# A change to a kernel

A Trainium2 kernel in raw Bass. Each change is traced through the code before it is run; then its result is given, and at the end why.

## The inputs

From the reference program:

~~~python
kernel_name = 'mk_conv_seq_d2_conv_nchw64_r2_2a6a9c'
~~~

The reference program's inputs, by name, type and shape:

~~~text
x: float32 [8, 32, 128, 128]
L0_conv_conv_w: float32 [72, 32]
L0_conv_bn_gamma: float32 [72]
L0_conv_bn_beta: float32 [72]
L0_conv_bn_mean: float32 [72]
L0_conv_bn_var: float32 [72]
L0_conv_lamb_l: float32 [32]
L0_conv_lamb_h: float32 [32]
L0_conv_inside_all: float32 [32, 1, 1]
L1_conv_w1: float32 [32, 32, 20, 20]
~~~

## The kernel

This version passes the check below. Parts that the changes do not touch are left out, as marked.

~~~python
from contextlib import ExitStack
import numpy as np
import concourse.bass as bass
from concourse import mybir
N, C, H = 8, 32, 128
MODES = 20
GROUPS, TAPS = 8, 9
J, Q, S = 4, 3, 2
PHI = 6
B10 = 10
SLOTS = 16
KINDS = 32
FRQ = S * PHI
PLANE = FRQ * B10
NINT, NCOL, NROW = 2 * PLANE, 2 * FRQ * 8, S * 2 * 4 * B10
NCOEF = NINT + NCOL + NROW
NT = TAPS + 2
NTG = GROUPS * TAPS
NLOG = NTG + 2
TERMS = 6
BLURRED = 5
NCOLS = N + N - BLURRED
GRP = PHI * B10
HALF = 33
NW = 2 * HALF
NF = MODES + 1
TRIPLES = 12
BPAD = 32
REACH = 4
O_TW = 0
O_LH = O_TW + 2 * NW
O_TURN = O_LH + 3 * H
O_BT = O_TURN + S * Q * C
NINV = O_BT + N * N
O_ONE = 0
# ... lines 36 to 38 left out
O_SEL = O_M3 + C
NTAP = O_SEL + 128
P_L, P_H, P_IN = 0, C, 2 * C
P_GAMMA = 3 * C
P_BETA, P_MEAN, P_VAR = P_GAMMA + 1, P_GAMMA + 2, P_GAMMA + 3
NPAR = P_GAMMA + 4
# ... lines 45 to 47 left out
def column(s, b):
    return b if s == 0 else (MODES - b) % MODES
# ... lines 50 to 55 left out
def blur_matrix(n):
    k = gaussian()
    m = np.zeros((n, n))
    for o in range(n):
        for i in range(2 * REACH + 1):
            m[o, min(max(o + i - REACH, 0), n - 1)] += k[i]
    return m
# ... lines 63 to 70 left out
        for at in (0, 14):
# ... lines 72 to 96 left out
    for cl in range(4):
# ... lines 98 to 176 left out
def hartley_conv_kernel(nc, x, lt_in, t2_in, coef_in, basis_in, inv_in, tap_in, params, conv_wt, mix_w, out):
    fp32 = mybir.dt.float32
    ALU = mybir.AluOpType
    ACT = mybir.ActivationFunctionType
    AX = mybir.AxisListType
    HC = C // 2
    def view(ap, *dims):
        return bass.AP(tensor=ap.tensor, offset=ap.offset, ap=[ap.ap[0], *[list(d) for d in dims]])
    ctx = ExitStack()
    with ctx:
        def sb(name, shape):
            return ctx.enter_context(nc.sbuf_tensor(name, shape, fp32))
        def sem(name):
            return ctx.enter_context(nc.semaphore(name))
        RING = 3
# ... lines 192 to 198 left out
        par = sb("par", [NLOG, NPAR])
        conv_sb = sb("conv_sb", [C, NTG])
        w_sb = sb("w_sb", [128, S * GRP, C])
# ... lines 202 to 215 left out
        xht = sb("xht", [128, 2, PLANE])
        spread = sb("spread", [128, N, PLANE])
        acc = sb("acc", [128, N, PLANE])
        eo = sb("eo", [128, GRP, 3, N])
        eo_raw = sb("eo_raw", [128, N - BLURRED, GRP, 3])
        idle = sb("idle", [128, 256])
        mixin = sb("mixin", [128, GRP, 3, 4, NCOLS])
        mixed = sb("mixed", [Q * C, 2, S, 2, NCOLS, BPAD])
        modes = sb("modes", [128, 2, (HC + 2) * NF + 1])
        cols = sb("cols", [128, 2, TRIPLES, NW])
        rows = sb("rows", [128, 2, C // 2, 2, H])
        ps = ctx.enter_context(nc.psum_tensor("ps", [128, 8, 512], fp32))
        lt_here, t2_here, taps_here, coef_here, inv_here = map(
            sem, ("lt_here", "t2_here", "taps_here", "coef_here", "inv_here"))
# ... lines 230 to 233 left out
        logit_done, tanh_done, taps_done, sel_done, kb_done, coef_done = map(
            sem, ("logit_done", "tanh_done", "taps_done", "sel_done", "kb_done", "coef_done"))
        row_coef_done, row_step, row_done, col_step, terms_done, xht_done = map(
            sem, ("row_coef_done", "row_step", "row_done", "col_step", "terms_done", "xht_done"))
        spread_done, acc_done, eo_done, raw_done, raw_step = map(
            sem, ("spread_done", "acc_done", "eo_done", "raw_done", "raw_step"))
        zeroed, placed_act, placed_dve, mix_done, mixed_act, mixed_dve, shares_done = map(
            sem, ("zeroed", "placed_act", "placed_dve", "mix_done", "mixed_act", "mixed_dve", "shares_done"))
        gaps_zero, turned, modes_act, modes_dve, t_done, cols_act, cols_dve = map(
            sem, ("gaps_zero", "turned", "modes_act", "modes_dve", "t_done", "cols_act", "cols_dve"))
        f_done, rows_act, rows_dve = map(sem, ("f_done", "rows_act", "rows_dve"))
        out_done = [sem(f"out_done{i}") for i in range(2)]
        B_S2, B_COEF = 4, 6
        LOGIT, SELECT, QFN = 16, 16, 256
        B_TURN, B_T, B_F, B_MIX = 1, 3, (5, 6, 7), 4
        def inv(offset, *dims):
            return view(k_inv[:, offset:offset + 1], *dims)
        block = ctx.enter_context(nc.Block())
        CHUNKS = [(s, r, 6 if s == 0 else 5) for s in range(3) for r in range(2)]
        PLACED = (1, 1, 2, 2, 3, 3)
        ROUND = 3
        SHARES = {n: sum(1 for m in range(BLURRED, N) if blur_matrix(N)[n, m]) for n in range(N)}
        def shares_until(n):
            return sum(SHARES[i] for i in range(n + 1))
        @block.sync
        def _(sp):
            by_pair = x.rearrange("n (k g) h w -> n k (g h w)", g=2).rearrange("n k (q e) -> n q k e", e=2 * H)
            def load(n, hs):
                u = n % RING
                if n >= RING:
                    sp.wait_ge(s1_done, (n - RING) * 2 + hs + 1)
                for m in range(2):
                    k = slice(8 * m + 4 * hs, 8 * m + 4 * hs + 4)
                    sp.dma_start(x_ring[:, u, k, :, :].rearrange("q k r w -> q k (r w)"),
                                 by_pair[n, :, k, :]).then_inc(x_here[u][hs], 16)
            sp.dma_start(k_lt[:, :], lt_in).then_inc(lt_here, 16)
            load(0, 0)
            load(0, 1)
            sp.dma_start(k_t2[:, :, :, :].rearrange("p a s k -> p (a s k)"), t2_in).then_inc(t2_here, 16)
            load(1, 0)
            sp.dma_start(par[:, :], params).then_inc(taps_here, 16)
            sp.dma_start(conv_sb[:, :], conv_wt).then_inc(taps_here, 16)
            sp.dma_start(k_tap[:, :], tap_in).then_inc(taps_here, 16)
            load(1, 1)
            for quad in range(4):
                sp.dma_start(k_coef[32 * quad:32 * quad + NT, :], coef_in[quad]).then_inc(coef_here, 16)
            sp.dma_start(k_basis[:, :, :].rearrange("p f m -> p (f m)"), basis_in).then_inc(coef_here, 16)
            load(2, 0)
            load(2, 1)
            sp.dma_start(k_inv[:, :], inv_in).then_inc(inv_here, 16)
            part = S * GRP // 2
            for n in range(3, N):
                for hs in range(2):
                    load(n, hs)
                if n in (4, 5):
                    cut = slice((n - 4) * part, (n - 3) * part)
                    sp.dma_start(w_sb[:, cut, :], mix_w[:, cut, :]).then_inc(weights_here[n - 4], 16)
            out_pair = out.rearrange("n (k g) h w -> n k (g h w)", g=2).rearrange("n k (q e) -> n q k e", e=2 * H)
            for n in range(N):
                u = n % 2
                for s in range(3):
                    sp.wait_ge(rows_act, n * ROUND + PLACED[2 * s])
                    sp.wait_ge(rows_dve, n * ROUND + PLACED[2 * s])
                    sp.dma_start(out_pair[n, :, s:HC:3, :],
                                 rows[:, u, s:HC:3, :, :].rearrange("q k r w -> q k (r w)")
                                 ).then_inc(out_done[u], 16)
            for u in range(2):
                sp.wait_ge(out_done[u], 48 * (N // 2))
        @block.tensor
        def _(pe):
            mm = nc.tensor.matmul
            def keep_busy(count):
                for _ in range(count):
                    mm(ps[:, 0, 0:256], idle[:, 0:128], idle[:, :], start=True, stop=True)
            def stage1(n, hs, r):
                u = n % RING
                if r == 0:
                    pe.wait_ge(x_here[u][hs], 32 * (n // RING) + 32)
                    if n >= 1:
                        pe.wait_ge(y_done, 2 * n - 1 + hs)
                for m in range(2):
                    for g in range(2):
                        k = 8 * m + 4 * hs
                        last = mm(ps[64 * m:64 * m + 64, 2 * hs + g, :], k_lt[64 * g:64 * g + 64, 64 * r:64 * r + 64],
                                  x_ring[64 * g:64 * g + 64, u, k:k + 4, r, :], start=(r == 0), stop=(r == 1))
                if r == 1:
                    last.then_inc(s1_done, 1)
# ... lines 321 to 338 left out
            def logits(n):
                if n == 0:
                    pe.wait_ge(taps_here, 48)
                pe.wait_ge(d_done, n + 1)
                mm(ps[0:NTG, B_S2, LOGIT:LOGIT + 1], conv_sb[:, :], data[0:C, n % 2, 2, 0:1],
                   start=True, stop=True).then_inc(logit_done, 1)
            def select(n):
                pe.wait_ge(taps_done, n + 1)
                mm(view(ps[:, B_S2 + 1, SELECT:SELECT + 1], (32, 2), (1, HC)), k_tap[:, O_SEL:], taps_by_c[:, :],
                   start=True, stop=True).then_inc(sel_done, 1)
            def coefficients(n):
                if n == 0:
                    pe.wait_ge(coef_here, 80)
                pe.wait_ge(kb_done, n + 1)
                if n >= 1:
                    pe.wait_ge(terms_done, n)
                    pe.wait_ge(row_coef_done, n)
                for cl in range(4):
                    mm(ps[32 * cl:32 * cl + 32, B_COEF, 0:NINT], kb[32 * cl:32 * cl + NT, :],
                       k_coef[32 * cl:32 * cl + NT, 0:NINT], start=True, stop=True)
                for cl in range(4):
                    r = 32 * (cl ^ 1)
                    last = mm(ps[32 * cl:32 * cl + 32, B_COEF + 1, 0:NCOL + NROW], kb[r:r + NT, :],
                              k_coef[r:r + NT, NINT:], start=True, stop=True)
                last.then_inc(coef_done, 1)
            pe.wait_ge(idle_ready, 1)
            keep_busy(4)
# ... lines 366 to 373 left out
                if n >= 1:
                    stage2(n - 1)
                stage1(n, 1, 0)
                stage1(n, 1, 1)
                if n >= 1:
                    logits(n - 1)
            keep_busy(2)
            select(N - 2)
            stage2(N - 1)
            coefficients(N - 2)
            logits(N - 1)
            keep_busy(4)
            select(N - 1)
            keep_busy(2)
            coefficients(N - 1)
            keep_busy(8)
            pe.wait_ge(inv_here, 16)
            pe.wait_ge(terms_done, N)
            keep_busy(4)
            for half in weights_here:
                pe.wait_ge(half, 16)
            pe.wait_ge(zeroed, 2)
            pe.wait_ge(placed_act, 4)
            pe.wait_ge(placed_dve, 3)
            for hi in range(2):
                for bh in range(2):
                    for b in range(5 * bh, 5 * bh + 5):
                        for q in range(Q):
                            at = (b % 5) * 8 * NCOLS
                            grp = (hi * Q + q) * B10 + b
                            for s in range(S):
                                last = mm(ps[q * C:(q + 1) * C, B_MIX + 2 * hi + bh, at:at + 8 * NCOLS],
                                          w_sb[:, s * GRP + grp, :], mixin[:, grp, 1 - s:3 - s, :, :],
                                          start=(s == 0), stop=(s == 1))
                    last.then_inc(mix_done, 1)
            def turn(n):
                if n >= 2:
                    pe.wait_ge(modes_act, n - 1)
                    pe.wait_ge(modes_dve, n - 1)
                if SHARES[n]:
                    pe.wait_ge(shares_done, shares_until(n))
                for s in range(S):
                    for j in range(J):
                        here = [q for q in range(Q) if (Q * j + q <= MODES // 2 if s == 0
                                                        else 0 < Q * j + q < MODES // 2)]
                        a = Q * j + here[0] if s == 0 else MODES - (Q * j + here[-1])
                        first = here[0] if s == 0 else Q - 1 - here[-1]
                        size = len(here) * HC
                        for quad in range(4):
                            slot = a + quad % 2
                            at = O_TURN + (s * Q + first) * C + quad // 2 * HC
                            last = mm(ps[32 * quad:32 * quad + 32, B_TURN + n % 2, slot * HC:slot * HC + size],
                                      mixed[:, j % 2, s, j // 2, n, :],
                                      view(k_inv[0:Q * C, at:at + 1], (C, len(here)), (1, HC)),
                                      start=True, stop=True)
                last.then_inc(turned, 1)
            def await_modes(n):
                pe.wait_ge(modes_act, n + 1)
                pe.wait_ge(modes_dve, n + 1)
                if n >= 1:
                    pe.wait_ge(cols_act, n)
                    pe.wait_ge(cols_dve, n)
            def to_columns(n, u):
                for t in range(TRIPLES // 2):
                    first = 3 * t * NF
                    for half in range(2):
                        part = slice(64 * half, 64 * half + 64)
                        for kind in range(2):
                            at = O_TW + kind * NW
                            last = mm(ps[64 * kind:64 * kind + 64, B_T + half, t * NW:(t + 1) * NW],
                                      modes[part, u, first:first + 64], k_inv[part, at:at + NW],
                                      start=True, stop=True)
                        if t == TRIPLES // 2 - 1:
                            last.then_inc(t_done, 1)
            def to_rows(n, u, part, next_columns=False):
                if part == 0:
                    pe.wait_ge(cols_act, n + 1)
                    pe.wait_ge(cols_dve, n + 1)
                for k in range(3 * part, 3 * part + 3):
                    s, r, nt = CHUNKS[k]
                    if k >= 3:
                        pe.wait_ge(rows_dve if k % 2 == 0 else rows_act, n * ROUND + PLACED[k - 3])
                    elif n >= 1:
                        pe.wait_ge(rows_dve if k % 2 == 0 else rows_act, (n - 1) * ROUND + PLACED[k + 3])
                    if k == 2 and next_columns:
                        await_modes(n + 1)
                    for g in range(2):
                        last = mm(ps[64 * g:64 * g + 64, B_F[k % 3], 0:nt * NW],
                                  inv(O_LH + s * H + r * H // 2, (1, H // 2)),
                                  cols[:, u, 6 * g:6 * g + nt, :], start=True, stop=True)
                    last.then_inc(f_done, 1)
            pe.wait_ge(gaps_zero, 1)
            pe.wait_ge(mixed_dve, 2)
            pe.wait_ge(mixed_act, 2)
            turn(0)
            keep_busy(2)
            await_modes(0)
            to_columns(0, 0)
            turn(1)
            for n in range(N):
                to_rows(n, n % 2, 0, next_columns=n + 1 < N)
                if n + 1 < N:
                    to_columns(n + 1, (n + 1) % 2)
                if n + 2 < N:
                    turn(n + 2)
                to_rows(n, n % 2, 1)
        def place_modes(copy, half, n):
            part = slice(64 * half, 64 * half + 64)
            return copy(view(modes[part, n % 2, 0:1], (NF, HC), (1, NF)),
                        view(ps[part, B_TURN + n % 2, 0:1], (1, HC), (HC, NF)))
        def place_rows(copy, k, u):
            s, r, nt = CHUNKS[k]
            return copy(view(rows[:, u, s, r, 0:1], (3 * 2 * H, nt), (H - HALF, 2), (1, HALF)),
                        view(ps[:, B_F[k % 3], 0:1], (NW, nt), (HALF, 2), (1, HALF)))
        def unmix(copy, hi, bh):
            for par in range(2):
                at = 5 * bh if par == 0 else MODES - 5 * bh
                step = 1 if par == 0 else -1
                last = copy(view(mixed[:, hi, par, 0, 0, at:at + 1], (BPAD, 2 * NCOLS), (step * B10, 2), (step, 5)),
                            view(ps[0:Q * C, B_MIX + 2 * hi + bh, 4 * NCOLS * par:4 * NCOLS * par + 1],
                                 (1, 2 * NCOLS), (2 * NCOLS, 2), (8 * NCOLS, 5)))
            return last
        def beside(cl):
            return cl % 2 * 2 + cl // 2
        def place_blurred(copy, cl):
            part = slice(C * cl, C * cl + C)
            return copy(view(mixin[part, 0, 0, beside(cl), 0:1], (4 * NCOLS, 3 * GRP), (1, N)),
                        view(eo[part, 0, 0, 0:1], (N, 3 * GRP), (1, N)))
        def place_raw(copy, i, cl):
            part = slice(C * cl, C * cl + C)
            return copy(view(mixin[part, 0, 0, beside(cl), N + i:N + i + 1], (4 * NCOLS, 3 * GRP)),
                        view(eo_raw[part, i, 0, 0:1], (1, 3 * GRP)))
        @block.scalar
        def _(act):
            def spread_taps(n):
                act.wait_ge(logit_done, n + 1)
                act.wait_ge(tanh_done, n + 1)
                nc.scalar.activation(tanh_sb[0:NTG, :], ps[0:NTG, B_S2, LOGIT:LOGIT + 1], ACT.Tanh,
                                     bias=bn[0:NTG, 1:2], scale=bn[0:NTG, 0:1]).then_inc(tanh_done, 1)
                act.wait_ge(tanh_done, n + 2)
                nc.scalar.mul(taps_by_c[:, :], spreads[:, :], tanh_sb[:, 0:1]).then_inc(taps_done, 1)
            def keep_kb(n):
                act.wait_ge(sel_done, n + 1)
                nc.scalar.copy(kb[:, :], view(ps[:, B_S2 + 1, SELECT:SELECT + 1], (32, 2), (1, HC))).then_inc(kb_done, 1)
            def keep_row_coef(n):
                act.wait_ge(coef_done, n + 1)
                if n >= 1:
                    act.wait_ge(row_step, 3 * n - 2)
                nc.scalar.copy(row_coef[:, :], ps[:, B_COEF + 1, NCOL:NCOL + NROW]).then_inc(row_coef_done, 1)
            act.wait_ge(setup, 1)
            nc.scalar.activation(bn[:, 3:4], bn[:, 2:3], ACT.Sqrt).then_inc(root_done, 1)
            nc.scalar.activation(bn[:, 7:8], bn[:, 2:3], ACT.Tanh)
            act.wait_ge(taps_here, 48)
            nc.scalar.copy(tanh_sb[:, :], k_tap[:, O_ONE:O_ONE + 1]).then_inc(tanh_done, 1)
            act.wait_ge(spreads_done, 2)
            for n in range(1, N + 1):
                if n >= 2:
                    keep_kb(n - 2)
                    keep_row_coef(n - 2)
                if n == N:
                    act.wait_ge(eo_done, 3)
                    act.wait_ge(zeroed, 2)
                    place_blurred(nc.scalar.copy, 0)
                spread_taps(n - 1)
            keep_kb(N - 1)
            place_blurred(nc.scalar.copy, 1)
            keep_row_coef(N - 1)
            place_blurred(nc.scalar.copy, 2).then_inc(placed_act, 1)
            for i, classes in enumerate((range(4), range(2), range(2))):
                act.wait_ge(raw_done, 3 * i + 3)
                for cl in classes:
                    last = place_raw(nc.scalar.copy, i, cl)
                last.then_inc(placed_act, 1)
            for i in range(2):
                act.wait_ge(mix_done, 2 * i + 1)
                unmix(nc.scalar.copy, i, 0).then_inc(mixed_act, 1)
            def modes_step(n, u):
                act.wait_ge(turned, n + 1)
                if n >= 2:
                    act.wait_ge(t_done, n * 2 - 2)
                place_modes(nc.scalar.copy, 0, n).then_inc(modes_act, 1)
            def cols_step(n, u):
                act.wait_ge(t_done, n * 2 + 1)
                nc.scalar.copy(cols[:, u, 0:6, :], ps[:, B_T, 0:6 * NW]).then_inc(cols_act, 1)
            def rows_step(n, chunks):
                if n >= 2 and chunks[0] < 3:
                    act.wait_ge(out_done[n % 2], n // 2 * 48)
                for k in chunks:
                    act.wait_ge(f_done, n * 6 + k + 1)
                    place_rows(nc.scalar.copy, k, n % 2).then_inc(rows_act, 1)
            modes_step(0, 0)
            cols_step(0, 0)
            modes_step(1, 1)
            for n in range(N):
                rows_step(n, (0, 2))
                if n + 1 < N:
                    cols_step(n + 1, (n + 1) % 2)
                if n + 2 < N:
                    modes_step(n + 2, n % 2)
                rows_step(n, (4,))
        @block.vector
        def _(dve):
            tt, tr, stt = nc.vector.tensor_tensor, nc.vector.tensor_reduce, nc.vector.scalar_tensor_tensor
            nc.vector.memset(idle[:, :], 0.5).then_inc(idle_ready, 1)
            def setup_taps():
                dve.wait_ge(taps_here, 48)
                nc.vector.tensor_scalar(bn[:, 2:3], par[:, P_VAR:P_VAR + 1], 1e-5, None, ALU.add).then_inc(setup, 1)
                nc.vector.tensor_scalar(gain[:, 0, :], par[:, P_IN:P_IN + C], 1.0, None, ALU.add)
                nc.vector.tensor_scalar(gain[:, 1, :], par[:, P_H:P_H + C], 1.0, None, ALU.add)
                tt(gain[:, 2, :], par[:, P_IN:P_IN + C], par[:, P_L:P_L + C], ALU.mult).then_inc(setup, 1)
                dve.wait_ge(setup, 2)
                tt(gain[:, 3, :], gain[:, 0, :], par[:, P_L:P_L + C], ALU.mult)
                tt(gain[:, 4, :], gain[:, 1, :], k_tap[:, O_M2:O_M3], ALU.mult)
                tt(gain[:, 5, :], gain[:, 2, :], k_tap[:, O_M3:O_SEL], ALU.mult).then_inc(setup, 1)
                dve.wait_ge(setup, 3)
                tt(gain[:, 6, :], gain[:, 3, :], k_tap[:, O_M1:O_M2], ALU.mult)
                tt(gain[:, 7, :], gain[:, 4, :], gain[:, 5, :], ALU.add).then_inc(setup, 1)
                dve.wait_ge(setup, 4)
                tt(spreads[:, :], gain[:, 6, :], gain[:, 7, :], ALU.add).then_inc(spreads_done, 1)
                dve.wait_ge(root_done, 1)
                nc.vector.reciprocal(bn[:, 4:5], bn[:, 3:4]).then_inc(setup, 1)
                dve.wait_ge(setup, 5)
                tt(bn[:, 5:6], bn[:, 4:5], par[:, P_GAMMA:P_GAMMA + 1], ALU.mult).then_inc(setup, 1)
# ... lines 597 to 601 left out
            def turn_rows(n, hs):
                dve.wait_ge(s1_done, 2 * n + hs + 1)
                if n >= 2:
                    dve.wait_ge(s2_done, n - 1)
                nc.vector.transpose(view(y_sb[:, n % 2, 0, 8 * hs, 0:1], (KINDS, 8), (KINDS * HC, 4), (1, 32)),
                                    view(ps[:, 2 * hs, 0:1], (1, 1024))).then_inc(y_done, 1)
            def turn_columns(n):
                dve.wait_ge(s2_done, n + 1)
                if n >= 2:
                    dve.wait_ge(row_step, 3 * (n - 2) + 1)
                nc.vector.transpose(data[:, n % 2, :, :].rearrange("p a k -> p (a k)"),
                                    view(ps[:, B_S2, 0:1], (1, SLOTS), (32, C))).then_inc(d_done, 1)
            def products(n):
                u = n % 2
                dve.wait_ge(coef_done, n + 1)
                coef = lambda bank, at, *dims: view(ps[:, B_COEF + bank, at:at + 1], *dims)
                here = lambda slot, kind, *dims: view(data[:, u, slot, kind:kind + 1], *dims)
                tt(view(terms[:, u, 0, 0:1], (1, 2), (TERMS * B10, FRQ), (TERMS, B10)),
                   here(2, 0, (B10, 2), (KINDS, FRQ), (1, B10)), coef(0, 0, (PLANE, 2), (B10, FRQ), (1, B10)), ALU.mult)
                dve.wait_ge(row_coef_done, n + 1)
                tt(view(col_prod[:, 0, 0:1], (8 * FRQ, 2), (8, FRQ), (1, 4)), here(2, 20, (0, 2), (KINDS, FRQ), (1, 4)),
                   coef(1, 0, (8 * FRQ, 2), (8, FRQ), (1, 4)), ALU.mult)
                tt(view(col_prod[:, 0, 4:5], (8, 2 * FRQ), (2, 2), (1, 2)), here(0, 20, (0, 2 * FRQ), (KINDS, 2), (2, 2)),
                   coef(1, 4, (8, 2 * FRQ), (2, 2), (1, 2)), ALU.mult).then_inc(col_step, 1)
                dve.wait_ge(col_step, 2 * n + 1)
                tr(coef(0, QFN, (1, 2 * FRQ)), col_prod[:, :, :], AX.X, ALU.add).then_inc(col_step, 1)
                dve.wait_ge(col_step, 2 * n + 2)
                tt(view(terms[:, u, 0, 2:3], (1, 2), (TERMS * B10, FRQ), (TERMS, B10)),
                   view(k_basis[:, 0, 0:1], (PLANE, 2), (B10, FRQ), (1, B10)),
                   coef(0, QFN, (FRQ, 2), (1, FRQ), (0, B10)), ALU.mult).then_inc(terms_done, 1)
            def total(n):
                dve.wait_ge(terms_done, n + 1)
                dve.wait_ge(row_done, n + 1)
                if n == 2:
                    dve.wait_ge(acc_done, 1)
                elif 2 < n < BLURRED + 2:
                    dve.wait_ge(spread_done, n - 2)
                elif n >= BLURRED + 2:
                    dve.wait_ge(raw_done, 3 * (n - BLURRED - 1))
                tr(xht[:, n % 2, :], terms[:, n % 2, :, :], AX.X, ALU.add).then_inc(xht_done, 1)
            def raw_planes(n):
                i, u = n - BLURRED, n % 2
                dve.wait_ge(xht_done, n + 1)
                plus, minus = xht[:, u, 0:GRP], xht[:, u, GRP:]
                tt(eo_raw[:, i, :, 0], plus, minus, ALU.subtract).then_inc(raw_done, 1)
                tt(eo_raw[:, i, :, 1], plus, minus, ALU.add).then_inc(raw_done, 1)
                tt(eo_raw[:, i, :, 2], minus, plus, ALU.subtract).then_inc(raw_done, 1)
            def place(i):
                dve.wait_ge(raw_done, 3 * i + 3)
                for cl in (2, 3):
                    last = place_raw(nc.vector.tensor_copy, i, cl)
                last.then_inc(placed_dve, 1)
            turn_rows(0, 0)
            turn_rows(0, 1)
            setup_taps()
            for n in range(1, N):
                turn_rows(n, 0)
                if n >= 2:
                    products(n - 2)
                turn_columns(n - 1)
                if 2 <= n < N - 1:
                    total(n - 2)
                turn_rows(n, 1)
            total(N - 3)
            turn_columns(N - 1)
            products(N - 2)
            total(N - 2)
            dve.wait_ge(eo_done, 3)
            dve.wait_ge(zeroed, 2)
            place_blurred(nc.vector.tensor_copy, 3).then_inc(placed_dve, 1)
            products(N - 1)
            place(1)
            total(N - 1)
            raw_planes(N - 1)
            place(2)
            for quad in range(4):
                slot = NF - 1 if quad % 2 == 0 else 0
                last = nc.vector.memset(view(ps[32 * quad:32 * quad + 32, B_TURN, slot * HC:slot * HC + 1],
                                             (512, 2), (1, HC)), 0.0)
            last.then_inc(gaps_zero, 1)
            for i in range(2):
                dve.wait_ge(mix_done, 2 * i + 2)
                unmix(nc.vector.tensor_copy, i, 1).then_inc(mixed_dve, 1)
            weight = blur_matrix(N)
            def shares(n):
                done = shares_until(n - 1)
                for m in range(BLURRED, N):
                    if weight[n, m]:
                        if done == 0:
                            dve.wait_ge(mixed_act, 2)
                            dve.wait_ge(mixed_dve, 2)
                        if done > shares_until(n - 1):
                            dve.wait_ge(shares_done, done)
                        there = view(mixed[:, 0, 0, 0, n, 0:1], (NCOLS * BPAD, 8), (1, BPAD))
                        more = view(mixed[:, 0, 0, 0, N + m - BLURRED, 0:1], (NCOLS * BPAD, 8), (1, BPAD))
                        stt(there, more, float(weight[n, m]), there,
                            op0=ALU.mult, op1=ALU.add).then_inc(shares_done, 1)
                        done += 1
            def modes_step(n, u):
                dve.wait_ge(turned, n + 1)
                if n >= 2:
                    dve.wait_ge(t_done, n * 2 - 2)
                place_modes(nc.vector.tensor_copy, 1, n).then_inc(modes_dve, 1)
            def cols_step(n, u):
                dve.wait_ge(t_done, n * 2 + 2)
                nc.vector.tensor_copy(cols[:, u, 6:TRIPLES, :],
                                      ps[:, B_T + 1, 0:(TRIPLES - 6) * NW]).then_inc(cols_dve, 1)
            def rows_step(n, chunks):
                if n >= 2 and chunks[0] < 3:
                    dve.wait_ge(out_done[n % 2], n // 2 * 48)
                for k in chunks:
                    dve.wait_ge(f_done, n * 6 + k + 1)
                    place_rows(nc.vector.tensor_copy, k, n % 2).then_inc(rows_dve, 1)
            shares(1)
            modes_step(0, 0)
            cols_step(0, 0)
            modes_step(1, 1)
            shares(2)
            for n in range(N):
                rows_step(n, (1,))
                if n + 1 < N:
                    cols_step(n + 1, (n + 1) % 2)
                if n + 2 < N:
                    modes_step(n + 2, n % 2)
                if n + 3 < N:
                    shares(n + 3)
                rows_step(n, (3, 5))
        @block.gpsimd
        def _(pool):
            tt = nc.gpsimd.tensor_tensor
            nc.gpsimd.memset(mixin[:, :, :, :, :], 0.0)
            nc.gpsimd.memset(mixed[:, :, :, :, :, :], 0.0)
            nc.gpsimd.memset(modes[:, :, :], 0.0).then_inc(zeroed, 1)
            def border_rows(n):
                u = n % 2
                pool.wait_ge(row_coef_done, n + 1)
                if n >= 2:
                    pool.wait_ge(xht_done, n - 1)
                for s in range(S):
                    at = 0 if s == 0 else 14
                    last = tt(view(row_prod[:, s, 0, 0, 0:1], (4 * B10, 2), (2 * B10, 2), (1, 2 * B10)),
                              view(data[:, u, at, 0:1], (0, 2), (KINDS, 2), (1, 2 * B10)),
                              view(row_coef[:, s * 8 * B10:s * 8 * B10 + 1], (4 * B10, 2), (2 * B10, 2), (1, 2 * B10)), ALU.mult)
                last.then_inc(row_step, 1)
                pool.wait_ge(row_step, 3 * n + 1)
                tt(view(row_half[:, 0, 0, 0, 0:1], (2 * B10, 4), (1, 2 * B10)),
                   view(row_prod[:, 0, 0, 0, 0:1], (4 * B10, 4), (1, 2 * B10)),
                   view(row_prod[:, 0, 0, 1, 0:1], (4 * B10, 4), (1, 2 * B10)), ALU.add).then_inc(row_step, 1)
                pool.wait_ge(row_step, 3 * n + 2)
                tt(view(row_fn[:, 0, 0, 0:1], (B10, 4), (1, B10)), view(row_half[:, 0, 0, 0, 0:1], (2 * B10, 4), (1, B10)),
                   view(row_half[:, 0, 0, 1, 0:1], (2 * B10, 4), (1, B10)), ALU.add).then_inc(row_step, 1)
                pool.wait_ge(row_step, 3 * n + 3)
                for s in range(S):
                    last = tt(view(terms[:, u, s * GRP, 4:5], (1, 2), (TERMS * B10, PHI), (TERMS, B10)),
                              view(k_basis[:, 2, s * GRP:s * GRP + 1], (PLANE, 2), (B10, PHI), (1, B10)),
                              view(row_fn[:, s, 0, 0:1], (B10, 2), (0, PHI), (1, B10)), ALU.mult)
                last.then_inc(row_done, 1)
            def blur(n):
                lo, hi = max(n - REACH, 0), min(n + REACH, N - 1) + 1
# ... lines 761 to 763 left out
                if n == 0:
                    pool.wait_ge(inv_here, 16)
                    tt(acc[:, lo:hi, :], src, weight, ALU.mult).then_inc(acc_done, 1)
                    return
                pool.wait_ge(acc_done, n)
                tt(spread[:, lo:hi, :], src, weight, ALU.mult).then_inc(spread_done, 1)
                pool.wait_ge(spread_done, n)
                tt(acc[:, lo:hi, :], acc[:, lo:hi, :], spread[:, lo:hi, :], ALU.add).then_inc(acc_done, 1)
            def planes():
                pool.wait_ge(acc_done, BLURRED)
                plus = view(acc[:, 0, 0:1], (PLANE, N), (1, GRP))
                minus = view(acc[:, 0, GRP:GRP + 1], (PLANE, N), (1, GRP))
                for plane, (a, b, op) in enumerate(((plus, minus, ALU.subtract), (plus, minus, ALU.add),
                                                    (minus, plus, ALU.subtract))):
                    tt(view(eo[:, 0, plane, 0:1], (1, N), (3 * N, GRP)), a, b, op).then_inc(eo_done, 1)
            def raw_planes(n):
                i, u = n - BLURRED, n % 2
                pool.wait_ge(xht_done, n + 1)
                plus, minus = xht[:, u, 0:GRP], xht[:, u, GRP:]
                tt(eo_raw[:, i, :, 0], plus, minus, ALU.subtract).then_inc(raw_done, 1)
                tt(eo_raw[:, i, :, 1], plus, minus, ALU.add).then_inc(raw_done, 1)
                tt(eo_raw[:, i, :, 2], minus, plus, ALU.subtract).then_inc(raw_done, 1)
            nc.gpsimd.memset(acc[:, REACH + 1:, :], 0.0)
            for n in range(N):
                border_rows(n)
                if n == 0:
                    nc.gpsimd.memset(rows[:, :, :, :, :], 0.0).then_inc(zeroed, 1)
                if n == BLURRED:
                    planes()
                if n < BLURRED:
                    blur(n)
                if BLURRED <= n < N - 1:
                    raw_planes(n)
def kernel(**inputs):
    import concourse.bacc as bacc
    from concourse.bass_utils import run_bass_kernel_spmd
    lt, t2, coef, basis = forward_tables()
    order = np.array([channel(p) for p in range(C)])
# ... lines 802 to 834 left out
    args = [nc.dram_tensor(k, a.shape, mybir.dt.from_np(a.dtype), kind="ExternalInput").ap()
            for k, a in arrays.items()]
    out = nc.dram_tensor("out", (N, C, H, H), mybir.dt.float32, kind="ExternalOutput").ap()
# ... lines 838 to 841 left out
~~~

## The check

Each version is built for the chip and then run in the instruction-level simulator with its race detector on. The run must end, and the outputs must be finite and agree with the reference within bounds. A version can fail by a data race, a semaphore race, a deadlock, NaN or inf, wrong values, a read of memory that it has not written, or a refusal by the build. The simulator fills memory that was never written with NaN and refuses most reads of bytes that still belong to an earlier tile.

## Change 1, to the kernel above

~~~diff
--- before.py
+++ after.py
@@ -19,7 +19,8 @@
 NLOG = NTG + 2
 TERMS = 6
 BLURRED = 5
-NCOLS = N + N - BLURRED
+FIRST = N + 1
+LATE = N - BLURRED - 1
 GRP = PHI * B10
 HALF = 33
 NW = 2 * HALF
@@ -219,8 +220,10 @@
         eo = sb("eo", [128, GRP, 3, N])
         eo_raw = sb("eo_raw", [128, N - BLURRED, GRP, 3])
         idle = sb("idle", [128, 256])
-        mixin = sb("mixin", [128, GRP, 3, 4, NCOLS])
-        mixed = sb("mixed", [Q * C, 2, S, 2, NCOLS, BPAD])
+        mixin = sb("mixin", [128, GRP, 3, 4, FIRST])
+        mixin_late = sb("mixin_late", [128, GRP, 3, 4, LATE])
+        mixed = sb("mixed", [Q * C, 2, S, 2, FIRST, BPAD])
+        mixed_late = sb("mixed_late", [Q * C, 2, S, 2, LATE, BPAD])
         modes = sb("modes", [128, 2, (HC + 2) * NF + 1])
         cols = sb("cols", [128, 2, TRIPLES, NW])
         rows = sb("rows", [128, 2, C // 2, 2, H])
@@ -237,15 +240,17 @@
             sem, ("row_coef_done", "row_step", "row_done", "col_step", "terms_done", "xht_done"))
         spread_done, acc_done, eo_done, raw_done, raw_step = map(
             sem, ("spread_done", "acc_done", "eo_done", "raw_done", "raw_step"))
-        zeroed, placed_act, placed_dve, mix_done, mixed_act, mixed_dve, shares_done = map(
-            sem, ("zeroed", "placed_act", "placed_dve", "mix_done", "mixed_act", "mixed_dve", "shares_done"))
+        zeroed, placed_act, placed_dve, late_act, late_dve = map(
+            sem, ("zeroed", "placed_act", "placed_dve", "late_act", "late_dve"))
+        mix_done, mixed_act, late_mix_done, late_mixed, shares_done = map(
+            sem, ("mix_done", "mixed_act", "late_mix_done", "late_mixed", "shares_done"))
         gaps_zero, turned, modes_act, modes_dve, t_done, cols_act, cols_dve = map(
             sem, ("gaps_zero", "turned", "modes_act", "modes_dve", "t_done", "cols_act", "cols_dve"))
         f_done, rows_act, rows_dve = map(sem, ("f_done", "rows_act", "rows_dve"))
         out_done = [sem(f"out_done{i}") for i in range(2)]
         B_S2, B_COEF = 4, 6
         LOGIT, SELECT, QFN = 16, 16, 256
-        B_TURN, B_T, B_F, B_MIX = 1, 3, (5, 6, 7), 4
+        B_TURN, B_T, B_F, B_MIX, B_LATE = 4, 1, (3, 6, 7), 0, 0
         def inv(offset, *dims):
             return view(k_inv[:, offset:offset + 1], *dims)
         block = ctx.enter_context(nc.Block())
@@ -377,35 +382,49 @@
                 stage1(n, 1, 1)
                 if n >= 1:
                     logits(n - 1)
+            def mix(part):
+                hi, bh = part // 2, part % 2
+                for b in range(5 * bh, 5 * bh + 5):
+                    for q in range(Q):
+                        at = b % 5 * 8 * FIRST
+                        grp = (hi * Q + q) * B10 + b
+                        for s in range(S):
+                            last = mm(ps[q * C:(q + 1) * C, B_MIX + part, at:at + 8 * FIRST],
+                                      w_sb[:, s * GRP + grp, :], mixin[:, grp, 1 - s:3 - s, :, :],
+                                      start=(s == 0), stop=(s == 1))
+                last.then_inc(mix_done, 1)
+            def mix_late(part):
+                if part == 0:
+                    pe.wait_ge(late_act, 2)
+                    pe.wait_ge(late_dve, 1)
+                hi, bh = part // 2, part % 2
+                for b in range(5 * bh, 5 * bh + 5):
+                    for q in range(Q):
+                        at = (hi * B10 + b) * 8 * LATE
+                        grp = (hi * Q + q) * B10 + b
+                        for s in range(S):
+                            last = mm(ps[q * C:(q + 1) * C, B_LATE, at:at + 8 * LATE],
+                                      w_sb[:, s * GRP + grp, :], mixin_late[:, grp, 1 - s:3 - s, :, :],
+                                      start=(s == 0), stop=(s == 1))
+                last.then_inc(late_mix_done, 1)
             keep_busy(2)
             select(N - 2)
             stage2(N - 1)
             coefficients(N - 2)
             logits(N - 1)
-            keep_busy(4)
-            select(N - 1)
-            keep_busy(2)
-            coefficients(N - 1)
-            keep_busy(8)
+            keep_busy(6)
             pe.wait_ge(inv_here, 16)
-            pe.wait_ge(terms_done, N)
-            keep_busy(4)
             for half in weights_here:
                 pe.wait_ge(half, 16)
             pe.wait_ge(zeroed, 2)
-            pe.wait_ge(placed_act, 4)
-            pe.wait_ge(placed_dve, 3)
-            for hi in range(2):
-                for bh in range(2):
-                    for b in range(5 * bh, 5 * bh + 5):
-                        for q in range(Q):
-                            at = (b % 5) * 8 * NCOLS
-                            grp = (hi * Q + q) * B10 + b
-                            for s in range(S):
-                                last = mm(ps[q * C:(q + 1) * C, B_MIX + 2 * hi + bh, at:at + 8 * NCOLS],
-                                          w_sb[:, s * GRP + grp, :], mixin[:, grp, 1 - s:3 - s, :, :],
-                                          start=(s == 0), stop=(s == 1))
-                    last.then_inc(mix_done, 1)
+            pe.wait_ge(placed_act, 1)
+            pe.wait_ge(placed_dve, 1)
+            mix(0)
+            select(N - 1)
+            mix(1)
+            coefficients(N - 1)
+            mix(2)
+            mix(3)
             def turn(n):
                 if n >= 2:
                     pe.wait_ge(modes_act, n - 1)
@@ -463,14 +482,27 @@
                                   cols[:, u, 6 * g:6 * g + nt, :], start=True, stop=True)
                     last.then_inc(f_done, 1)
             pe.wait_ge(gaps_zero, 1)
-            pe.wait_ge(mixed_dve, 2)
-            pe.wait_ge(mixed_act, 2)
+            pe.wait_ge(mixed_act, 4)
             turn(0)
-            keep_busy(2)
+            mix_late(0)
             await_modes(0)
             to_columns(0, 0)
             turn(1)
-            for n in range(N):
+            pe.wait_ge(terms_done, N)
+            pe.wait_ge(row_coef_done, N)
+            to_rows(0, 0, 0, next_columns=True)
+            mix_late(1)
+            to_columns(1, 1)
+            to_rows(0, 0, 1)
+            mix_late(2)
+            mix_late(3)
+            to_rows(1, 1, 0)
+            turn(2)
+            to_rows(1, 1, 1)
+            await_modes(2)
+            to_columns(2, 0)
+            turn(3)
+            for n in range(2, N):
                 to_rows(n, n % 2, 0, next_columns=n + 1 < N)
                 if n + 1 < N:
                     to_columns(n + 1, (n + 1) % 2)
@@ -489,20 +521,31 @@
             for par in range(2):
                 at = 5 * bh if par == 0 else MODES - 5 * bh
                 step = 1 if par == 0 else -1
-                last = copy(view(mixed[:, hi, par, 0, 0, at:at + 1], (BPAD, 2 * NCOLS), (step * B10, 2), (step, 5)),
-                            view(ps[0:Q * C, B_MIX + 2 * hi + bh, 4 * NCOLS * par:4 * NCOLS * par + 1],
-                                 (1, 2 * NCOLS), (2 * NCOLS, 2), (8 * NCOLS, 5)))
+                last = copy(view(mixed[:, hi, par, 0, 0, at:at + 1], (BPAD, 2 * FIRST), (step * B10, 2), (step, 5)),
+                            view(ps[0:Q * C, B_MIX + 2 * hi + bh, 4 * FIRST * par:4 * FIRST * par + 1],
+                                 (1, 2 * FIRST), (2 * FIRST, 2), (8 * FIRST, 5)))
+            return last
+        def unmix_late(copy, hi):
+            for par in range(2):
+                at = 0 if par == 0 else MODES
+                step = 1 if par == 0 else -1
+                src = hi * B10 * 8 * LATE + 4 * LATE * par
+                last = copy(view(mixed_late[:, hi, par, 0, 0, at:at + 1], (BPAD, 2 * LATE), (step * B10, 2), (step, B10)),
+                            view(ps[0:Q * C, B_LATE, src:src + 1], (1, 2 * LATE), (2 * LATE, 2), (8 * LATE, B10)))
             return last
         def beside(cl):
             return cl % 2 * 2 + cl // 2
         def place_blurred(copy, cl):
             part = slice(C * cl, C * cl + C)
-            return copy(view(mixin[part, 0, 0, beside(cl), 0:1], (4 * NCOLS, 3 * GRP), (1, N)),
+            return copy(view(mixin[part, 0, 0, beside(cl), 0:1], (4 * FIRST, 3 * GRP), (1, N)),
                         view(eo[part, 0, 0, 0:1], (N, 3 * GRP), (1, N)))
         def place_raw(copy, i, cl):
             part = slice(C * cl, C * cl + C)
-            return copy(view(mixin[part, 0, 0, beside(cl), N + i:N + i + 1], (4 * NCOLS, 3 * GRP)),
-                        view(eo_raw[part, i, 0, 0:1], (1, 3 * GRP)))
+            if i == 0:
+                to = view(mixin[part, 0, 0, beside(cl), N:N + 1], (4 * FIRST, 3 * GRP))
+            else:
+                to = view(mixin_late[part, 0, 0, beside(cl), i - 1:i], (4 * LATE, 3 * GRP))
+            return copy(to, view(eo_raw[part, i, 0, 0:1], (1, 3 * GRP)))
         @block.scalar
         def _(act):
             def spread_taps(n):
@@ -526,27 +569,32 @@
             act.wait_ge(taps_here, 48)
             nc.scalar.copy(tanh_sb[:, :], k_tap[:, O_ONE:O_ONE + 1]).then_inc(tanh_done, 1)
             act.wait_ge(spreads_done, 2)
-            for n in range(1, N + 1):
+            for n in range(1, N):
                 if n >= 2:
                     keep_kb(n - 2)
                     keep_row_coef(n - 2)
-                if n == N:
-                    act.wait_ge(eo_done, 3)
-                    act.wait_ge(zeroed, 2)
-                    place_blurred(nc.scalar.copy, 0)
                 spread_taps(n - 1)
+            keep_kb(N - 2)
+            act.wait_ge(eo_done, 3)
+            act.wait_ge(zeroed, 2)
+            place_blurred(nc.scalar.copy, 0)
+            keep_row_coef(N - 2)
+            place_blurred(nc.scalar.copy, 1)
+            def place(i):
+                act.wait_ge(raw_done, 3 * i + 3)
+                for cl in range(2):
+                    last = place_raw(nc.scalar.copy, i, cl)
+                return last
+            place(0).then_inc(placed_act, 1)
+            spread_taps(N - 1)
             keep_kb(N - 1)
-            place_blurred(nc.scalar.copy, 1)
-            keep_row_coef(N - 1)
-            place_blurred(nc.scalar.copy, 2).then_inc(placed_act, 1)
-            for i, classes in enumerate((range(4), range(2), range(2))):
-                act.wait_ge(raw_done, 3 * i + 3)
-                for cl in classes:
-                    last = place_raw(nc.scalar.copy, i, cl)
-                last.then_inc(placed_act, 1)
-            for i in range(2):
-                act.wait_ge(mix_done, 2 * i + 1)
-                unmix(nc.scalar.copy, i, 0).then_inc(mixed_act, 1)
+            for part in range(4):
+                if part == 2:
+                    keep_row_coef(N - 1)
+                    place(1).then_inc(late_act, 1)
+                act.wait_ge(mix_done, part + 1)
+                unmix(nc.scalar.copy, part // 2, part % 2).then_inc(mixed_act, 1)
+            place(2).then_inc(late_act, 1)
             def modes_step(n, u):
                 act.wait_ge(turned, n + 1)
                 if n >= 2:
@@ -561,10 +609,23 @@
                 for k in chunks:
                     act.wait_ge(f_done, n * 6 + k + 1)
                     place_rows(nc.scalar.copy, k, n % 2).then_inc(rows_act, 1)
+            def unmix_late_step(hi):
+                act.wait_ge(late_mix_done, 2 * hi + 2)
+                unmix_late(nc.scalar.copy, hi).then_inc(late_mixed, 1)
             modes_step(0, 0)
             cols_step(0, 0)
             modes_step(1, 1)
-            for n in range(N):
+            rows_step(0, (0, 2))
+            cols_step(1, 1)
+            unmix_late_step(0)
+            rows_step(0, (4,))
+            unmix_late_step(1)
+            rows_step(1, (0, 2))
+            modes_step(2, 0)
+            rows_step(1, (4,))
+            cols_step(2, 0)
+            modes_step(3, 1)
+            for n in range(2, N):
                 rows_step(n, (0, 2))
                 if n + 1 < N:
                     cols_step(n + 1, (n + 1) % 2)
@@ -650,7 +711,7 @@
                 dve.wait_ge(raw_done, 3 * i + 3)
                 for cl in (2, 3):
                     last = place_raw(nc.vector.tensor_copy, i, cl)
-                last.then_inc(placed_dve, 1)
+                return last
             turn_rows(0, 0)
             turn_rows(0, 1)
             setup_taps()
@@ -662,38 +723,45 @@
                 if 2 <= n < N - 1:
                     total(n - 2)
                 turn_rows(n, 1)
+            plus = view(acc[:, 0, 0:1], (PLANE, N), (1, GRP))
+            minus = view(acc[:, 0, GRP:GRP + 1], (PLANE, N), (1, GRP))
+            dve.wait_ge(acc_done, BLURRED)
+            tt(view(eo[:, 0, 1, 0:1], (1, N), (3 * N, GRP)), plus, minus, ALU.add).then_inc(eo_done, 1)
+            tt(view(eo[:, 0, 2, 0:1], (1, N), (3 * N, GRP)), minus, plus, ALU.subtract).then_inc(eo_done, 1)
             total(N - 3)
             turn_columns(N - 1)
+            dve.wait_ge(eo_done, 3)
+            dve.wait_ge(zeroed, 2)
+            place_blurred(nc.vector.tensor_copy, 2)
+            place_blurred(nc.vector.tensor_copy, 3)
+            place(0).then_inc(placed_dve, 1)
             products(N - 2)
             total(N - 2)
-            dve.wait_ge(eo_done, 3)
-            dve.wait_ge(zeroed, 2)
-            place_blurred(nc.vector.tensor_copy, 3).then_inc(placed_dve, 1)
-            products(N - 1)
-            place(1)
-            total(N - 1)
-            raw_planes(N - 1)
-            place(2)
+            dve.wait_ge(kb_done, N)
             for quad in range(4):
                 slot = NF - 1 if quad % 2 == 0 else 0
                 last = nc.vector.memset(view(ps[32 * quad:32 * quad + 32, B_TURN, slot * HC:slot * HC + 1],
                                              (512, 2), (1, HC)), 0.0)
             last.then_inc(gaps_zero, 1)
-            for i in range(2):
-                dve.wait_ge(mix_done, 2 * i + 2)
-                unmix(nc.vector.tensor_copy, i, 1).then_inc(mixed_dve, 1)
+            products(N - 1)
+            place(1)
+            total(N - 1)
+            raw_planes(N - 1)
+            place(2).then_inc(late_dve, 1)
             weight = blur_matrix(N)
-            def shares(n):
-                done = shares_until(n - 1)
-                for m in range(BLURRED, N):
+            def shares(n, images):
+                done = shares_until(n - 1) + sum(1 for m in range(BLURRED, images[0]) if weight[n, m])
+                for m in images:
                     if weight[n, m]:
-                        if done == 0:
-                            dve.wait_ge(mixed_act, 2)
-                            dve.wait_ge(mixed_dve, 2)
+                        if m == BLURRED:
+                            dve.wait_ge(mixed_act, 4)
+                            more = view(mixed[:, 0, 0, 0, N, 0:1], (FIRST * BPAD, 8), (1, BPAD))
+                        else:
+                            dve.wait_ge(late_mixed, 2)
+                            more = view(mixed_late[:, 0, 0, 0, m - BLURRED - 1, 0:1], (LATE * BPAD, 8), (1, BPAD))
                         if done > shares_until(n - 1):
                             dve.wait_ge(shares_done, done)
-                        there = view(mixed[:, 0, 0, 0, n, 0:1], (NCOLS * BPAD, 8), (1, BPAD))
-                        more = view(mixed[:, 0, 0, 0, N + m - BLURRED, 0:1], (NCOLS * BPAD, 8), (1, BPAD))
+                        there = view(mixed[:, 0, 0, 0, n, 0:1], (FIRST * BPAD, 8), (1, BPAD))
                         stt(there, more, float(weight[n, m]), there,
                             op0=ALU.mult, op1=ALU.add).then_inc(shares_done, 1)
                         done += 1
@@ -712,25 +780,39 @@
                 for k in chunks:
                     dve.wait_ge(f_done, n * 6 + k + 1)
                     place_rows(nc.vector.tensor_copy, k, n % 2).then_inc(rows_dve, 1)
-            shares(1)
+            raws = tuple(range(BLURRED, N))
+            shares(1, raws)
             modes_step(0, 0)
             cols_step(0, 0)
             modes_step(1, 1)
-            shares(2)
-            for n in range(N):
+            shares(2, raws[:1])
+            rows_step(0, (1,))
+            cols_step(1, 1)
+            rows_step(0, (3, 5))
+            shares(2, raws[1:])
+            rows_step(1, (1,))
+            modes_step(2, 0)
+            shares(3, raws)
+            rows_step(1, (3, 5))
+            cols_step(2, 0)
+            modes_step(3, 1)
+            shares(4, raws)
+            for n in range(2, N):
                 rows_step(n, (1,))
                 if n + 1 < N:
                     cols_step(n + 1, (n + 1) % 2)
                 if n + 2 < N:
                     modes_step(n + 2, n % 2)
                 if n + 3 < N:
-                    shares(n + 3)
+                    shares(n + 3, raws)
                 rows_step(n, (3, 5))
         @block.gpsimd
         def _(pool):
             tt = nc.gpsimd.tensor_tensor
             nc.gpsimd.memset(mixin[:, :, :, :, :], 0.0)
+            nc.gpsimd.memset(mixin_late[:, :, :, :, :], 0.0)
             nc.gpsimd.memset(mixed[:, :, :, :, :, :], 0.0)
+            nc.gpsimd.memset(mixed_late[:, :, :, :, :, :], 0.0)
             nc.gpsimd.memset(modes[:, :, :], 0.0).then_inc(zeroed, 1)
             def border_rows(n):
                 u = n % 2
@@ -769,13 +851,10 @@
                 tt(spread[:, lo:hi, :], src, weight, ALU.mult).then_inc(spread_done, 1)
                 pool.wait_ge(spread_done, n)
                 tt(acc[:, lo:hi, :], acc[:, lo:hi, :], spread[:, lo:hi, :], ALU.add).then_inc(acc_done, 1)
-            def planes():
+            def first_plane():
                 pool.wait_ge(acc_done, BLURRED)
-                plus = view(acc[:, 0, 0:1], (PLANE, N), (1, GRP))
-                minus = view(acc[:, 0, GRP:GRP + 1], (PLANE, N), (1, GRP))
-                for plane, (a, b, op) in enumerate(((plus, minus, ALU.subtract), (plus, minus, ALU.add),
-                                                    (minus, plus, ALU.subtract))):
-                    tt(view(eo[:, 0, plane, 0:1], (1, N), (3 * N, GRP)), a, b, op).then_inc(eo_done, 1)
+                tt(view(eo[:, 0, 0, 0:1], (1, N), (3 * N, GRP)), view(acc[:, 0, 0:1], (PLANE, N), (1, GRP)),
+                   view(acc[:, 0, GRP:GRP + 1], (PLANE, N), (1, GRP)), ALU.subtract).then_inc(eo_done, 1)
             def raw_planes(n):
                 i, u = n - BLURRED, n % 2
                 pool.wait_ge(xht_done, n + 1)
@@ -788,10 +867,10 @@
                 border_rows(n)
                 if n == 0:
                     nc.gpsimd.memset(rows[:, :, :, :, :], 0.0).then_inc(zeroed, 1)
-                if n == BLURRED:
-                    planes()
                 if n < BLURRED:
                     blur(n)
+                if n == BLURRED - 1:
+                    first_plane()
                 if BLURRED <= n < N - 1:
                     raw_planes(n)
 def kernel(**inputs):
~~~

### Trace

1. Hunks in order.
- `NCOLS` (11) becomes `FIRST` = 9 and `LATE` = 2.
- `mixin` and `mixed` shrink; `mixin_late` and `mixed_late` are added.
- New semaphores `late_act`, `late_dve`, `late_mix_done`, `late_mixed`; `mixed_dve` goes.
- Banks: `B_TURN` 4–5, `B_T` 1–2, `B_F` (3, 6, 7), `B_MIX` 0–3, `B_LATE` 0.
- PE: `mix(part)` is interleaved with `select(7)` and `coefficients(7)`; the `terms_done` wait before the mix goes; `mix_late` is added.
- PE tail: images 0 and 1 are unrolled, with four `mix_late` calls among them.
- `unmix`, `place_blurred`, `place_raw` get new strides; `unmix_late` is added.
- ACT: does all four `unmix`, `place(0..2)` and two `unmix_late_step`.
- DVE: writes `eo` planes 1 and 2; the gap memset moves up behind `kb_done`; `shares` takes a list.
- Pool: two more memsets; `first_plane` replaces `planes`.

2. Space and shapes. `mixin` was 60·12·11·4 = 31680 bytes; now 25920 + 5760, the same. `mixed` splits 9 + 2 likewise. `mix` writes up to column 4·72 + 72 = 360, `mix_late` up to 19·16 + 16 = 320, both within one bank. Each group is `start` at s=0 and its partner directly after, so no two groups are open together. `unmix_late` writes columns 0..19 (par 0) and 20 down to 1 (par 1), inside `BPAD` = 32. Pool touches SBUF only.

3. First writers. Pool memsets `mixin_late` and `mixed_late` before the `modes` memset that carries `zeroed`; ACT and DVE pass `wait_ge(zeroed, 2)` before their first placement. Does `eo_done` ≥ 3 remain unambiguous? It gets one increment from `first_plane` and two from DVE, three in all, so 3 needs every one. DVE reads `acc` behind `dve.wait_ge(acc_done, BLURRED)`; `blur(4)` depends on `total(4)`, issued in loop trip n=6, earlier. `raw_done`: Pool gives 1–6, DVE 7–9, and DVE's `place(1)` waits for 6 before `raw_planes(7)`. That keeps the count ordered.

4. `mix` into banks 0–3. The last readers are the `turn_rows(7, hs)` transposes. PE waits `placed_dve` ≥ 1, carried by DVE's `place(0)`, later in the same FIFO queue; `stage2` is left out, so its waits are not counted. `mixin` column 8 and the blurred columns come from ACT (classes 0, 1) and DVE (2, 3), covered by `placed_act` ≥ 1 and `placed_dve` ≥ 1. ACT reads bank `part` after `mix_done` ≥ part+1 while PE writes bank part+1, a different bank.

5. Banks 4–7 during the mix. `select(7)` writes bank 5 after `taps_done` 8, which follows `logit_done` 8, which follows `d_done` 8, so `turn_columns(7)` has finished. The gap memset writes banks 4 and 5 behind `dve.wait_ge(kb_done, N)`; `keep_kb(7)` is the last reader of bank 5, and the Tanh read of bank 4 was awaited through `tanh_done` 9 before it. `coefficients(7)` keeps its waits `kb_done` 8, `terms_done` 7, `row_coef_done` 7. No cycle forms: `kb_done` 8 needs `select(7)`, which needs only `placed_*` and `spread_taps(7)`, all issued before DVE's wait.

6. Start of the tail. `pe.wait_ge(mixed_act, 4)` frees banks 0–3 for `mix_late(0)` (bank 0), `to_columns(0, 0)` (banks 1, 2) and chunk k=0 (bank 3). The removed `terms_done` wait returns as `pe.wait_ge(terms_done, N)` with `row_coef_done` 8 before banks 6 and 7 are reused. `mix_late(0)` waits `late_act` 2 and `late_dve` 1, both issued before the first `modes_step` on their engines.

7. Bank 0 in the tail. All four `mix_late` parts write `ps[q * C:(q + 1) * C, B_LATE, ...]`: parts 0–1 columns 0–159, parts 2–3 columns 160–319, partitions 0–95. `unmix_late_step(0)` waits `late_mix_done` ≥ 2 and reads bank 0, columns 0–159, partitions 0–95. What orders that read against `mix_late(2)`?
- `mix_late` waits only `if part == 0`.
- PE order: `mix_late(1)`, `to_columns(1, 1)`, `to_rows(0, 0, 1)`, `mix_late(2)`, `mix_late(3)`.
- Waits in `to_rows(0, 0, 1)`: k=3 `rows_act` ≥ 1, k=4 `rows_dve` ≥ 1, k=5 `rows_act` ≥ 2. `to_columns` has none.
- ACT order: `rows_step(0, (0, 2))` brings `rows_act` to 2, then `cols_step(1, 1)`, `unmix_late_step(0)`, `rows_step(0, (4,))`.
PE's latest view of ACT is `rows_act` = 2, raised before the read. The route through DVE, `rows_dve` = 1, is chunk 1, which depends on `f_done` only. PE never waits on `late_mixed`. In the other direction, ACT's read waits only for parts 0–1. The first PE wait that follows the read is `rows_act` ≥ 3 at k=1 of `to_rows(1, 1, 0)`, after both late parts. The Trainium skill, "PSUM — Partial Sum Buffer", states that two engines on one bank and quadrant collide even at disjoint columns, with wrong data for the reader, and that guarding goes by bank and quadrant, not address. The ACT read and 60 PE matmuls on bank 0, quadrants 0–2, are unordered on every schedule, and both are released by nearby events.

8. `unmix_late_step(1)` waits `late_mix_done` ≥ 4; bank 0 has no later writer, so this read stands ordered.

9. `shares` counts. Nonzero weights within reach 4 give SHARES = 0, 1, 2, 3, 3, …, taking the taps of the omitted `gaussian` as nonzero. `shares(1, raws)`: count 1. `shares(2, (5,))`: done = 1, count 2. `shares(2, (6, 7))`: done = 2, waits `late_mixed` 2 and `shares_done` 2, count 3. `turn(2)` waits 3, `turn(3)` waits 6. These agree.

10. Deadlock in the unrolled part. `late_mixed` 2 needs `mix_late(3)`, which needs `rows_act` 2 and `rows_dve` 1, both earlier. `to_rows(1, 1, 0)` needs `rows_dve` 2 and 3 and `rows_act` 3, issued before `shares(2, raws[1:])` and `unmix_late_step(1)`. `to_rows(1, 1, 1)` needs `rows_act` 4, 5 and `rows_dve` 4, issued before each `modes_step(2, 0)`. `await_modes(2)` needs `turned` 3, already issued. `turn(3)` needs `shares(3)`, placed before `rows_step(1, (3, 5))`. From n=2 the loops match the old ones, through n=7 with no further turn or columns. Every wait can be met.

11. Weighing. Space, operands, first writers, counts and progress hold. One fault remains: `unmix_late_step(0)` on ACT reads bank 0 with nothing ordering it against `mix_late(2)` and `mix_late(3)` writing the same bank and quadrants. The columns are disjoint, so a check by address alone would miss it, which leaves some room for a pass. The forecast is a data race in the form of a PSUM bank conflict on bank 0.

Verdict before the run: it fails with a data race (chance of passing: 14 in 100).

### Result

The version failed with a data race.

~~~text
PsumBankConflict: PSUM bank conflict (core 0): Activation READ(ps) and the earlier PE WRITE(ps) both use PSUM bank 0, partitions 0-31, and nothing orders them: the earlier instruction is PE instruction #782 and engine Activation is only synchronized with PE instructions through #772.
Prior Instruction I-1083 :  PE Matmult out=[dt.float32@ps_set+160:[[4096, 32], [1, 16]]] in=[dt.float32@mixin_late_set+720:[[1440, 128], [1, 16]], dt.float32@w_sb_set+2880:[[3840, 128], [1, 32]]] start_tensor_calc=False stop_tensor_calc=True tile_size=(128, 32) tile_position=(0, 0) 
Current Instruction I-1785 : ACT TensorCopy wait:S[late_mix_done]>=2 out=[dt.float32@mixed_late_set:[[512, 96], [32, 4], [1, 20]]] in=[dt.float32@ps_set:[[4096, 96], [1, 4], [4, 2], [16, 10]]] 
~~~

## Trying a fix

Step 7 found it: ACT's `wait:S[late_mix_done]>=2` read is `unmix_late_step(0)`; PE #782, column 160, belongs to `mix_late(2)`, beyond the #772 that ACT has awaited. A repair must make PE wait for `late_mixed` 1 before part 2, when that copy has finished.

~~~diff
--- before.py
+++ after.py
@@ -398,4 +398,6 @@
                     pe.wait_ge(late_act, 2)
                     pe.wait_ge(late_dve, 1)
+                elif part == 2:
+                    pe.wait_ge(late_mixed, 1)
                 hi, bh = part // 2, part % 2
                 for b in range(5 * bh, 5 * bh + 5):
~~~

Parts 2 and 3 now follow the first ACT read, and `unmix_late_step(1)` already waits for 4. No cycle: ACT's first late copy needs `mix_late(1)`, `to_columns(1, 1)` and chunks 0 and 2, all issued before the new wait. The second `late_mixed` increment follows that wait through `late_mix_done` 4. The remaining risk is a later fault in the unrolled tail that the stop concealed; recounted banks and counts show none. Chance of passing: 89 in 100.

The patched version passed the check.

The run confirms that the one PE wait removes the conflict and adds no deadlock; the patched version was not run on a chip. The patch cures the fault. The cause's "A repair must make PE wait" is too strong: `act.wait_ge(late_mix_done, 4)` would also order both reads after the last write.

## Why change 1 failed

The rule that decides the case comes from the Trainium skill, "PSUM — Partial Sum Buffer": two engines must be ordered per bank and quadrant, even at disjoint columns. Before the change each mix part had its own bank, `B_MIX + 2 * hi + bh`.

A run on a chip goes wrong when the accesses overlap in time: that page reports a collision error and wrong data for the reader.

The trace in hindsight. The forecast was right. Step 7 decided it, with the right bank and pair; its waits (`rows_act` 1 and 2, `rows_dve` 1) and 60 matmuls recount correctly. It missed that ACT is also ordered behind `t_done` ≥ 3 in `cols_step(1, 1)`, still short of `mix_late(2)`. Its "depends on `f_done` only" leaves out the waits that DVE passes before chunk 1, such as `mixed_act` ≥ 4, `turned` ≥ 2 and `t_done` ≥ 2; none of them follows the ACT read.

Step 5 is false in "needs only `placed_*` and `spread_taps(7)`": PE first passes `inv_here`, `weights_here`, `zeroed` ≥ 2 and the waits of `coefficients(N - 2)` and `logits(N - 1)`. The patched version shares those lines and does not deadlock. Step 10's "with no further turn or columns" holds for n = 7 alone: from n = 2 the loops still issue `turn(n + 2)` through n = 5 and `to_columns(n + 1, ...)` through n = 6.

Step 3's "`blur(4)` depends on `total(4)`" rests on left-out lines of `blur`; step 9 assumed nonzero `gaussian` taps.

The message settles step 11's doubt: the check goes by bank and partitions, not address. The patched version passed, so the check found no second fault behind the first.

To carry over. When several matmul batches are packed into disjoint columns of one PSUM bank and another engine reads between them, check that each read is ordered, by a direct wait or through a chain of waits, against every PE write to that bank and quadrant: after the writes that come before it, and before the writes that come later, whichever columns they use.
